# A change to a kernel

A Trainium2 kernel in raw Bass. Each change is traced through the code before it is run; then its result is given, and at the end why.

## The inputs

From the reference program:

~~~python
kernel_name = 'mk_dlrm_tower_d1_rec_r8_0fd68d'
~~~

The reference program's inputs, by name, type and shape:

~~~text
dense_ctx: float32 [512, 16]
ids: int32 [512, 32]
tbl_0: float32 [1000, 64]
tbl_1: float32 [1000, 64]
tbl_2: float32 [1000, 64]
tbl_3: float32 [12500, 64]
tbl_4: float32 [125000, 64]
tbl_5: float32 [12500, 64]
tbl_6: float32 [12500, 64]
tbl_7: float32 [1250, 64]
tbl_8: float32 [12500, 64]
tbl_9: float32 [12500, 64]
tbl_10: float32 [12500, 64]
tbl_11: float32 [12500, 64]
tbl_12: float32 [12500, 64]
tbl_13: float32 [12500, 64]
tbl_14: float32 [125000, 64]
tbl_15: float32 [1000, 64]
tbl_16: float32 [1000, 64]
tbl_17: float32 [12500, 64]
tbl_18: float32 [1250, 64]
tbl_19: float32 [12500, 64]
tbl_20: float32 [1250, 64]
tbl_21: float32 [12500, 64]
tbl_22: float32 [12500, 64]
tbl_23: float32 [1250, 64]
tbl_24: float32 [12500, 64]
tbl_25: float32 [1000, 64]
tbl_26: float32 [1000, 64]
tbl_27: float32 [1000, 64]
tbl_28: float32 [1000, 64]
tbl_29: float32 [1000, 64]
tbl_30: float32 [12500, 64]
tbl_31: float32 [12500, 64]
W_top1: float32 [512, 512]
b_top1: float32 [512]
W_top2: float32 [512, 256]
b_top2: float32 [256]
W_top3: float32 [256, 1]
L0_rec_kernel: float32 [64, 496, 64]
~~~

## The kernel

This version passes the check below.

~~~python
import concourse.bass as bass
from concourse import mybir
from contextlib import ExitStack
F32 = mybir.dt.float32
F32R = mybir.dt.float32r
I32 = mybir.dt.int32
MULT = mybir.AluOpType.mult
ADD = mybir.AluOpType.add
SUB = mybir.AluOpType.subtract
IS_EQUAL = mybir.AluOpType.is_equal
NOT_EQUAL = mybir.AluOpType.not_equal
COPY = mybir.ActivationFunctionType.Copy
RELU = mybir.ActivationFunctionType.Relu
P = 128
FEATURES, EMB, BATCH = 32, 64, 512
BTILES = BATCH // P
COUPLES = FEATURES // 2
TABLE_ROWS = (1000, 1000, 1000, 12500, 125000, 12500, 12500, 1250, 12500, 12500, 12500, 12500, 12500, 12500,
              125000, 1000, 1000, 12500, 1250, 12500, 1250, 12500, 12500, 1250, 12500, 1000, 1000, 1000, 1000,
              1000, 12500, 12500)
DUPLICATED = 4
HOT_COUPLES = (0, 2)
GATHERED = tuple(k for k in range(COUPLES) if k not in HOT_COUPLES)
EARLY_FEATURES = [j for j in range(DUPLICATED) if j // 2 in GATHERED]
ITEMS = [("feature", j) for j in EARLY_FEATURES] + [("couple", k) for k in GATHERED if 2 * k >= DUPLICATED]
HOT = 2 * len(HOT_COUPLES)
HOT_ROWS = 1000
HOT_CHUNKS = 8
HOT_PARTS = HOT_ROWS // HOT_CHUNKS
HOT_FEATURES = [n for n in range(FEATURES) if TABLE_ROWS[n] == HOT_ROWS][:HOT]
COLD_FEATURES = [n for n in range(FEATURES) if n not in HOT_FEATURES]
ORDER = [HOT_FEATURES[2 * HOT_COUPLES.index(k) + h] if k in HOT_COUPLES else
         COLD_FEATURES[2 * GATHERED.index(k) + h] for k in range(COUPLES) for h in range(2)]
TILES = [(j, m) for j in range(1, FEATURES) for m in range((j + 1) // 2)]
NTILES = len(TILES)
ROUND = 4
ROUNDS = NTILES // ROUND
STEPS = NTILES // 2
CHUNK = 16
CHUNKS = NTILES // CHUNK
CHUNK_ROUNDS = CHUNK // ROUND
BLOCK_ROUNDS = P // (2 * ROUND)
BLOCKS = ROUNDS // BLOCK_ROUNDS
STRIP = 32
PAIRS = FEATURES * (FEATURES - 1) // 2
DENSE = 16
H1, H2 = 512, 256
H1T, H2T = H1 // P, H2 // P
AHEAD = 6
EARLY = 4
HOT_AHEAD = 0
PRO = "H0 K0 H1 A0 h2 A1 X0 g2 M0 K1 X1 H3 M1 A2 A3"
PROA = "T0 T1 K0 T2 T3 P0 P1 X0 P2 K1 X1 P3"
PROP = "L0 L1 T0 L2 C0 T1 C1 L3"
STEP0 = 2
POOL_FROM = 10
LAG_FROM = 3
TABLE_SLOTS = 4
X_SLOTS = 4
M_SLOTS = 6
HOT_SLOTS = 16
K_SLOTS = 3
PROD_SLOTS = 4
BIL_SLOTS = 3
def first_tile(j):
    return j // 2 * ((j + 1) // 2)
def item_step(n):
    kind, i = ITEMS[n]
    j = i if kind == "feature" else 2 * i
    last = i if kind == "feature" else 2 * i + 1
    slot_free = -(-first_tile(max(0, last - M_SLOTS + 1)) // 2)
    ahead = max(0, first_tile(j) - (EARLY if kind == "feature" else AHEAD)) // 2
    return max(slot_free, ahead, item_step(n - 1) + 1 if n else 0)
def items_of(k):
    return [n for n, (kind, i) in enumerate(ITEMS) if (i // 2 if kind == "feature" else i) == k]
def copies_before(n):
    return sum(kind == "couple" for kind, _ in ITEMS[:n])
def hot_step(k):
    slot_free = -(-first_tile(max(0, 2 * k + 2 - M_SLOTS)) // 2)
    return max(slot_free, (first_tile(2 * k) - HOT_AHEAD) // 2)
def position(f):
    return 2 * HOT_COUPLES[f // 2] + f % 2
def chunk_round(q):
    return max(0, CHUNK_ROUNDS * q - 5)
def high_round(q):
    return max(q > 1, chunk_round(q) - 3)
def z_row(tile, second):
    r = tile // ROUND
    return r // BLOCK_ROUNDS, STRIP * (tile % ROUND) + 2 * (r % BLOCK_ROUNDS) + second
def build(nc, ids, ids_hot, tables, kpairs, dense_rows, w1, b1, w2, b2, w3, out):
    items_at, hot_at, chunks_at, high_at = {}, {}, {}, {}
    for n in range(len(ITEMS)):
        items_at.setdefault(item_step(n), []).append(n)
    for k in HOT_COUPLES:
        hot_at.setdefault(hot_step(k), []).append(k)
    for q in range(CHUNKS):
        chunks_at.setdefault(chunk_round(q), []).append(q)
        high_at.setdefault(high_round(q), []).append(q)
    uses = [("hot", k) for k in HOT_COUPLES] + [("tiles", g) for g in range(STEPS)]
    bil_slot = {use: n % BIL_SLOTS for n, use in enumerate(uses)}
    before = {use: uses[n - BIL_SLOTS] for n, use in enumerate(uses) if n >= BIL_SLOTS}
    ctx = ExitStack()
    with ctx:
        def sb(name, shape, dt=F32):
            return ctx.enter_context(nc.sbuf_tensor(name, shape, dt))
        def sem(name):
            return ctx.enter_context(nc.semaphore(name))
        ids_sb = sb("ids_sb", [P, BTILES, FEATURES], I32)
        x_rows = sb("x_rows", [P, X_SLOTS, BTILES, 2 * EMB])
        hot_row = sb("hot_row", [P, HOT_CHUNKS])
        hot_table = sb("hot_table", [P, TABLE_SLOTS, HOT_CHUNKS, 2, EMB], F32R)
        one_hot = sb("one_hot", [P, HOT_SLOTS - 4, BATCH], F32R)
        ident = sb("ident", [P, P])
        x_t = sb("x_t", [P, COUPLES, BATCH])
        x_split = sb("x_split", [P, 2, 2, BATCH], F32R)
        moving = sb("moving", [P, M_SLOTS, 2, BATCH], F32R)
        k_raw = sb("k_raw", [P, 2, CHUNK // 2 * P])
        k_split = sb("k_split", [P, 2, 2, CHUNK // 2 * P], F32R)
        k_st = sb("k_st", [P, K_SLOTS, CHUNK, P], F32R)
        prod = sb("prod", [P, PROD_SLOTS, 2, BATCH])
        pick = sb("pick", [P, 2 * STRIP - 2])
        late = sb("late", [P, 3, BLOCKS, BATCH])
        z_t = late[:, 0, :, :]
        dense_sb = late[:, 1, :, :]
        w1_sb = late[:, 2, :, :]
        b1_sb = sb("b1_sb", [P, H1T])
        w2_sb = sb("w2_sb", [P, H1T, H2])
        b2_sb = sb("b2_sb", [P, H2T])
        w3_sb = sb("w3_sb", [P, H2T])
        y_sb = sb("y_sb", [1, BATCH])
        early = late[:, :, :, :].rearrange("p a b n -> p (a b) n")
        hot_ids = early[:, 0:HOT, :].bitcast(I32)
        hot_raw = early[:, HOT:2 * HOT, :].rearrange("p f (c e) -> p f c e", e=EMB)
        one_hots = [one_hot[0:HOT_PARTS, i, :] for i in range(HOT_SLOTS - 4)] + [
            x_split[0:HOT_PARTS, i // 2, i % 2, :] for i in range(4)]
        h2_t = prod[:, 0, :, :]
        h1_t = prod[:, 1:3, :, :].rearrange("p a b n -> p (a b) n")
        bil = ctx.enter_context(nc.psum_tensor("bil", [P, BIL_SLOTS, 2, BATCH], F32))
        z_ps = ctx.enter_context(nc.psum_tensor("z_ps", [P, BATCH], F32))
        t_ps = ctx.enter_context(nc.psum_tensor("t_ps", [P, BATCH], F32))
        ids_in = sem("ids_in")
        weights_in = sem("weights_in")
        zeroed = sem("zeroed")
        pick_zeroed = sem("pick_zeroed")
        ident_ready = sem("ident_ready")
        pick_ready = sem("pick_ready")
        gathered = [[sem(f"gathered{i}_{h}") for h in range(2)] for i in range(X_SLOTS)]
        rows_numbered = sem("rows_numbered")
        hot_in = [sem(f"hot_in{f}") for f in range(HOT)]
        hot_high = sem("hot_high")
        hot_low = sem("hot_low")
        hot_made = sem("hot_made")
        hot_used = sem("hot_used")
        hot_added = sem("hot_added")
        hot_ready = sem("hot_ready")
        transposed = sem("transposed")
        x_high = sem("x_high")
        x_low = sem("x_low")
        x_ready = sem("x_ready")
        x_copied = sem("x_copied")
        k_in = [sem(f"k_in{i}") for i in range(2)]
        k_high = sem("k_high")
        k_low = sem("k_low")
        k_low_late = sem("k_low_late")
        k_placed = [sem(f"k_placed{i}") for i in range(K_SLOTS)]
        bil_done = sem("bil_done")
        prod_done = sem("prod_done")
        summed = sem("summed")
        z_copied = sem("z_copied")
        h1_sum = sem("h1_sum")
        h1_ready = sem("h1_ready")
        h2_sum = sem("h2_sum")
        h2_ready = sem("h2_ready")
        y_sum = sem("y_sum")
        y_ready = sem("y_ready")
        y_out = sem("y_out")
        block = ctx.enter_context(nc.Block())
        @block.gpsimd
        def _(pool):
            pool.wait_ge(zeroed, 1)
            nc.gpsimd.affine_select(out=ident[:, :], in_=ident[:, :], compare_op=NOT_EQUAL, fill=1.0,
                                    base=0, pattern=[[-1, P]], channel_multiplier=1).then_inc(ident_ready, 1)
            nc.gpsimd.iota(hot_row[0:HOT_PARTS, :], pattern=[[1, HOT_CHUNKS]], base=0,
                           channel_multiplier=HOT_CHUNKS,
                           allow_small_or_imprecise_dtypes=True).then_inc(rows_numbered, 1)
            pool.wait_ge(ids_in, 16)
            for n, k in enumerate(GATHERED):
                if n >= X_SLOTS:
                    pool.wait_ge(transposed, items_of(GATHERED[n - X_SLOTS])[-1] + 1)
                for half in range(2):
                    for c in range(BTILES):
                        nc.gpsimd.indirect_dma_start(
                            x_rows[:, n % X_SLOTS, c, half * EMB:(half + 1) * EMB], None, tables[2 * k + half],
                            bass.IndirectOffsetOnAxis(ap=ids_sb[:, c, 2 * k + half:2 * k + half + 1], axis=0),
                        ).then_inc(gathered[n % X_SLOTS][half], 16)
            for q in range(POOL_FROM, CHUNKS):
                pool.wait_ge(k_high, q + 1)
                nc.gpsimd.tensor_tensor(k_split[:, q % 2, 1, :], k_raw[:, q % 2, :],
                                        k_split[:, q % 2, 0, :].bitcast(F32), SUB).then_inc(k_low_late, 1)
        @block.sync
        def _(sp):
            sp.dma_start(ids_sb[:, :, :], ids).then_inc(ids_in, 16)
            def load_hot(f):
                sp.dma_start(hot_ids[0:HOT_PARTS, f, :],
                             ids_hot[f:f + 1, :].broadcast_to([HOT_PARTS, BATCH])).then_inc(hot_in[f], 16)
                sp.dma_start(hot_raw[0:HOT_PARTS, f, :, :],
                             tables[position(f)].rearrange("(p c) e -> p c e", c=HOT_CHUNKS)).then_inc(hot_in[f], 16)
            for f in range(HOT):
                load_hot(f)
                if f == 1:
                    sp.dma_start(k_raw[:, 0, :], kpairs[0, :, :]).then_inc(k_in[0], 16)
            sp.dma_start(k_raw[:, 1, :], kpairs[1, :, :]).then_inc(k_in[1], 16)
            half = CHUNK // 2
            for q in range(CHUNKS):
                if q == K_SLOTS:
                    sp.wait_ge(hot_low, HOT)
                    sp.wait_ge(hot_made, HOT_CHUNKS * HOT)
                    for dst, src in ((dense_sb, dense_rows), (w1_sb, w1), (b1_sb[:, :], b1),
                                     (w2_sb[:, :, :], w2), (b2_sb[:, :], b2), (w3_sb[:, :], w3)):
                        sp.dma_start(dst, src).then_inc(weights_in, 16)
                sp.wait_ge(k_high, q + 1)
                if q < POOL_FROM:
                    sp.wait_ge(k_low, q + 1)
                else:
                    sp.wait_ge(k_low_late, q - POOL_FROM + 1)
                if q + 2 < CHUNKS:
                    sp.dma_start(k_raw[:, q % 2, :], kpairs[q + 2, :, :]).then_inc(k_in[q % 2], 16)
                if q >= K_SLOTS:
                    sp.wait_ge(bil_done, (q - K_SLOTS + 1) * CHUNK // 2)
                for tiles in range(2):
                    for part in range(2):
                        sp.dma_start(
                            k_st[part * EMB:(part + 1) * EMB, q % K_SLOTS, tiles * half:(tiles + 1) * half, :].bitcast(F32),
                            k_split[tiles * EMB:(tiles + 1) * EMB, q % 2, part, :].bitcast(F32).rearrange(
                                "p (t n) -> p t n", t=half),
                        ).then_inc(k_placed[q % K_SLOTS], 16)
            sp.wait_ge(y_ready, 1)
            sp.dma_start(out, y_sb[:, :]).then_inc(y_out, 16)
            sp.wait_ge(y_out, 16)
        @block.scalar
        def _(act):
            def split_k(q):
                act.wait_ge(k_in[q % 2], 16 * (q // 2 + 1))
                if q >= 2:
                    act.wait_ge(k_placed[(q - 2) % K_SLOTS], 64 * ((q - 2) // K_SLOTS + 1))
                nc.scalar.activation(k_split[:, q % 2, 0, :], k_raw[:, q % 2, :], COPY).then_inc(k_high, 1)
            def split_table(f):
                act.wait_ge(hot_in[f], 32)
                if f >= TABLE_SLOTS:
                    act.wait_ge(hot_used, HOT_CHUNKS * (f - TABLE_SLOTS + 1))
                nc.scalar.activation(hot_table[0:HOT_PARTS, f % TABLE_SLOTS, :, 0, :], hot_raw[0:HOT_PARTS, f, :, :],
                                     COPY).then_inc(hot_high, 1)
            def wait_for_slot(j):
                last = j - M_SLOTS
                if last >= 0 and first_tile(last + 1) > 0:
                    act.wait_ge(bil_done, (first_tile(last + 1) - 1) // 2 + 1)
                if last >= 0 and last // 2 in HOT_COUPLES:
                    act.wait_ge(hot_added, 2 * HOT_COUPLES.index(last // 2) + last % 2 + 1)
            def prepare_hot(f):
                j = position(f)
                slot = bil_slot["hot", j // 2]
                act.wait_ge(hot_used, HOT_CHUNKS * (f + 1))
                wait_for_slot(j)
                for part in range(2):
                    for copy in range(2):
                        last = nc.scalar.activation(
                            moving[copy * EMB:(copy + 1) * EMB, j % M_SLOTS, part, :],
                            bil[part * EMB:(part + 1) * EMB, slot, f % 2, :], COPY)
                last.then_inc(hot_ready, 1)
            def prepare_feature(n):
                j = ITEMS[n][1]
                rows = slice(j % 2 * EMB, (j % 2 + 1) * EMB)
                act.wait_ge(transposed, n + 1)
                wait_for_slot(j)
                nc.scalar.activation(moving[:, j % M_SLOTS, 0, :], t_ps[:, :], COPY).then_inc(x_high, 1)
                act.wait_ge(x_low, n + 1)
                nc.scalar.activation(x_t[rows, j // 2, :], t_ps[rows, :], COPY).then_inc(x_ready, 1)
            def prepare_couple(n):
                k = ITEMS[n][1]
                act.wait_ge(transposed, n + 1)
                s = n % 2
                if n >= 2 and ITEMS[n - 2][0] == "couple":
                    act.wait_ge(x_copied, 2 * copies_before(n - 2) + 2)
                nc.scalar.activation(x_split[:, s, 0, :], t_ps[:, :], COPY).then_inc(x_high, 1)
                for feature in range(2):
                    wait_for_slot(2 * k + feature)
                    rows = slice(feature * EMB, (feature + 1) * EMB)
                    for part in range(2):
                        if part == 0:
                            act.wait_ge(x_high, n + 1)
                        else:
                            act.wait_ge(x_low, n + 1)
                        for copy in range(2):
                            last = nc.scalar.activation(
                                moving[copy * EMB:(copy + 1) * EMB, (2 * k + feature) % M_SLOTS, part, :],
                                x_split[rows, s, part, :].bitcast(F32), COPY)
                    last.then_inc(x_copied, 1)
                    if feature == 0:
                        nc.scalar.activation(x_t[:, k, :], t_ps[:, :], COPY).then_inc(x_ready, 1)
            ops = {"T": split_table, "K": split_k, "P": prepare_hot, "X": prepare_feature}
            for op in PROA.split():
                ops[op[0]](int(op[1:]))
            for g in range(STEP0, STEPS):
                if g % 2 == 0:
                    for q in high_at.get(g // 2, []):
                        if q > 1:
                            split_k(q)
                for n in items_at.get(g, []):
                    if ITEMS[n][0] == "feature":
                        prepare_feature(n)
                    else:
                        prepare_couple(n)
            act.wait_ge(weights_in, 16 * 6)
            for n in range(H1T):
                act.wait_ge(h1_sum, n + 1)
                nc.scalar.activation(h1_t[:, n, :], bil[:, n // 2, n % 2, :], RELU,
                                     bias=b1_sb[:, n:n + 1]).then_inc(h1_ready, 1)
            for n in range(H2T):
                act.wait_ge(h2_sum, n + 1)
                nc.scalar.activation(h2_t[:, n, :], bil[:, 2, n, :], RELU, bias=b2_sb[:, n:n + 1]).then_inc(h2_ready, 1)
            act.wait_ge(y_sum, 1)
            nc.scalar.activation(y_sb[:, :], t_ps[0:1, :], COPY).then_inc(y_ready, 1)
        @block.vector
        def _(dve):
            nc.vector.memset(ident[:, :], 0.0).then_inc(zeroed, 1)
            nc.vector.memset(pick[:, :], 0.0).then_inc(pick_zeroed, 1)
            dve.wait_ge(pick_zeroed, 1)
            nc.vector.memset(pick[0:EMB, STRIP - 2:STRIP - 1], 1.0)
            nc.vector.memset(pick[EMB:P, STRIP - 1:STRIP], 1.0).then_inc(pick_ready, 1)
            def split_k(q):
                dve.wait_ge(k_high, q + 1)
                nc.vector.tensor_tensor(k_split[:, q % 2, 1, :], k_raw[:, q % 2, :],
                                        k_split[:, q % 2, 0, :].bitcast(F32), SUB).then_inc(k_low, 1)
            def make_hot(f, half=None):
                if half != 1:
                  dve.wait_ge(hot_high, f + 1)
                  nc.vector.tensor_tensor(hot_table[0:HOT_PARTS, f % TABLE_SLOTS, :, 1, :], hot_raw[0:HOT_PARTS, f, :, :],
                                        hot_table[0:HOT_PARTS, f % TABLE_SLOTS, :, 0, :].bitcast(F32), SUB).then_inc(hot_low, 1)
                if f == 0:
                    dve.wait_ge(rows_numbered, 1)
                for c in {None: range(HOT_CHUNKS), 0: range(4), 1: range(4, 8)}[half]:
                    made = f * HOT_CHUNKS + c
                    if made >= HOT_SLOTS:
                        dve.wait_ge(hot_used, made - HOT_SLOTS + 1)
                    nc.vector.tensor_scalar(one_hots[made % HOT_SLOTS], hot_ids[0:HOT_PARTS, f, :],
                                            hot_row[0:HOT_PARTS, c:c + 1], None, IS_EQUAL).then_inc(hot_made, 1)
            def add_hot(f):
                j = position(f)
                rows = slice(j % 2 * EMB, (j % 2 + 1) * EMB)
                dve.wait_ge(hot_ready, f + 1)
                nc.vector.tensor_tensor(x_t[rows, j // 2, :], moving[EMB:P, j % M_SLOTS, 0, :].bitcast(F32),
                                        moving[EMB:P, j % M_SLOTS, 1, :].bitcast(F32), ADD).then_inc(hot_added, 1)
            def split_x(n):
                kind, i = ITEMS[n]
                dve.wait_ge(x_high, n + 1)
                parts = moving[:, i % M_SLOTS, :, :] if kind == "feature" else x_split[:, n % 2, :, :]
                nc.vector.tensor_tensor(parts[:, 1, :], t_ps[:, :], parts[:, 0, :].bitcast(F32),
                                        SUB).then_inc(x_low, 1)
            starts = {first_tile(2 * m + 2) - 1 for m in range(COUPLES)}
            def multiply(g):
                dve.wait_ge(bil_done, g + 1)
                if g >= PROD_SLOTS:
                    dve.wait_ge(summed, (g - PROD_SLOTS) // 2 + 1)
                for tile in (2 * g, 2 * g + 1):
                    m = TILES[tile][1]
                    if tile in starts:
                        if m in GATHERED:
                            dve.wait_ge(x_ready, items_of(m)[-1] + 1)
                        else:
                            dve.wait_ge(hot_added, 2 * HOT_COUPLES.index(m) + 2)
                slot = bil_slot["tiles", g]
                ma, mb = TILES[2 * g][1], TILES[2 * g + 1][1]
                if mb == ma + 1:
                    nc.vector.tensor_tensor(prod[:, g % PROD_SLOTS, :, :], bil[:, slot, :, :],
                                            x_t[:, ma:ma + 2, :], MULT).then_inc(prod_done, 1)
                else:
                    nc.vector.tensor_tensor(prod[:, g % PROD_SLOTS, 0, :], bil[:, slot, 0, :],
                                            x_t[:, ma, :], MULT)
                    nc.vector.tensor_tensor(prod[:, g % PROD_SLOTS, 1, :], bil[:, slot, 1, :],
                                            x_t[:, mb, :], MULT).then_inc(prod_done, 1)
            def finish_block(g):
                dve.wait_ge(summed, BLOCK_ROUNDS * (g + 1))
                if g == 0:
                    dve.wait_ge(weights_in, 16 * 6)
                nc.vector.tensor_tensor(z_t[:, g, :], z_ps[:, :], dense_sb[:, g, :], ADD).then_inc(z_copied, 1)
            ops = {"H": make_hot, "K": split_k, "A": add_hot, "X": split_x, "M": multiply, "h": lambda f: make_hot(f, 0), "g": lambda f: make_hot(f, 1)}
            for op in PRO.split():
                ops[op[0]](int(op[1:]))
            for g in range(STEP0, STEPS):
                if g % 2 == 0:
                    for q in chunks_at.get(g // 2, []):
                        if 1 < q < POOL_FROM:
                            split_k(q)
                for n in items_at.get(g, []):
                    if n < LAG_FROM:
                        split_x(n)
                if g % (2 * BLOCK_ROUNDS) == 2 and g > 2:
                    finish_block(g // (2 * BLOCK_ROUNDS) - 1)
                multiply(g)
                for n in items_at.get(g, []):
                    if n >= LAG_FROM:
                        split_x(n)
            finish_block(BLOCKS - 1)
        @block.tensor
        def _(pe):
            def wait_for_banks(*use):
                kind, n = before.get(use, (None, None))
                if kind == "tiles":
                    pe.wait_ge(prod_done, n + 1)
                if kind == "hot":
                    pe.wait_ge(hot_ready, 2 * HOT_COUPLES.index(n) + 2)
            def look_up(f):
                pe.wait_ge(hot_low, f + 1)
                slot = bil_slot["hot", HOT_COUPLES[f // 2]]
                if f % 2 == 0:
                    wait_for_banks("hot", HOT_COUPLES[f // 2])
                for c in range(HOT_CHUNKS):
                    made = f * HOT_CHUNKS + c
                    pe.wait_ge(hot_made, made + 1)
                    nc.tensor.matmul(
                        bil[:, slot, f % 2, :], hot_table[0:HOT_PARTS, f % TABLE_SLOTS, c, :, :].rearrange("p a e -> p (a e)"),
                        one_hots[made % HOT_SLOTS], start=(c == 0), stop=(c == HOT_CHUNKS - 1),
                    ).then_inc(hot_used, 1)
            def transpose(n):
                kind, i = ITEMS[n]
                k = i // 2 if kind == "feature" else i
                slot = GATHERED.index(k) % X_SLOTS
                for half in [i % 2] if kind == "feature" else [0, 1]:
                    pe.wait_ge(gathered[slot][half], 16 * BTILES * (GATHERED.index(k) // X_SLOTS + 1))
                if n >= 1:
                    pe.wait_ge(x_ready, n)
                for c in range(BTILES):
                    if kind == "feature":
                        for copy in range(2):
                            last = nc.tensor.matmul(
                                t_ps[copy * EMB:(copy + 1) * EMB, c * P:(c + 1) * P],
                                x_rows[:, slot, c, i % 2 * EMB:(i % 2 + 1) * EMB], ident[:, :],
                                tile_position=(0, copy * EMB))
                    else:
                        last = nc.tensor.transpose(t_ps[:, c * P:(c + 1) * P], x_rows[:, slot, c, :], ident[:, :])
                last.then_inc(transposed, 1)
            def contract(g):
                slot = bil_slot["tiles", g]
                wait_for_banks("tiles", g)
                for t in range(2):
                    tile = 2 * g + t
                    j = TILES[tile][0]
                    for part in range(2):
                        last = nc.tensor.matmul(
                            bil[:, slot, t, :], k_st[:, tile // CHUNK % K_SLOTS, tile % CHUNK, :],
                            moving[:, j % M_SLOTS, part, :], start=(part == 0), stop=(part == 1))
                last.then_inc(bil_done, 1)
            def step(g):
                if g % (CHUNK // 2) == 0:
                    q = g // (CHUNK // 2)
                    pe.wait_ge(k_placed[q % K_SLOTS], 64 * (q // K_SLOTS + 1))
                for j in sorted({TILES[2 * g][0], TILES[2 * g + 1][0]}):
                    if first_tile(j) >= 2 * g:
                        if j // 2 in HOT_COUPLES:
                            pe.wait_ge(hot_ready, 2 * HOT_COUPLES.index(j // 2) + j % 2 + 1)
                        elif j < DUPLICATED:
                            pe.wait_ge(x_low, ITEMS.index(("feature", j)) + 1)
                        else:
                            pe.wait_ge(x_copied, 2 * copies_before(ITEMS.index(("couple", j // 2))) + j % 2 + 1)
                contract(g)
            def sum_round(r):
                g, s = r // BLOCK_ROUNDS, r % BLOCK_ROUNDS
                pe.wait_ge(prod_done, 2 * r + 2)
                if s == 0 and g >= 1:
                    pe.wait_ge(z_copied, g)
                for c in range(ROUND):
                    last = nc.tensor.matmul(
                        z_ps[c * STRIP:(c + 1) * STRIP, :],
                        pick[:, STRIP - 2 - 2 * s:2 * STRIP - 2 - 2 * s],
                        prod[:, (2 * r + c // 2) % PROD_SLOTS, c % 2, :],
                        start=(s == 0), stop=(s == BLOCK_ROUNDS - 1), tile_position=(0, c * STRIP))
                last.then_inc(summed, 1)
            pe.wait_ge(ident_ready, 1)
            pe.wait_ge(pick_ready, 1)
            ops = {"L": look_up, "T": transpose, "C": step}
            for op in PROP.split():
                ops[op[0]](int(op[1:]))
            for g in range(STEP0, STEPS):
                r = g // 2
                for n in items_at.get(g, []):
                    transpose(n)
                step(g)
                if g % 2 == 1 and r >= 1:
                    sum_round(r - 1)
            sum_round(ROUNDS - 1)
            pe.wait_ge(weights_in, 16 * 6)
            pe.wait_ge(z_copied, BLOCKS - 1)
            for n in range(H1T):
                cols = slice(n * P, (n + 1) * P)
                for g in range(BLOCKS - 1):
                    nc.tensor.matmul(bil[:, n // 2, n % 2, :], w1_sb[:, g, cols], z_t[:, g, :],
                                     start=(g == 0), stop=False)
            pe.wait_ge(z_copied, BLOCKS)
            for n in range(H1T):
                nc.tensor.matmul(bil[:, n // 2, n % 2, :], w1_sb[:, BLOCKS - 1, n * P:(n + 1) * P],
                                 z_t[:, BLOCKS - 1, :], start=False, stop=True).then_inc(h1_sum, 1)
            for n in range(H1T):
                pe.wait_ge(h1_ready, n + 1)
                for m in range(H2T):
                    last = nc.tensor.matmul(bil[:, 2, m, :], w2_sb[:, n, m * P:(m + 1) * P], h1_t[:, n, :],
                                            start=(n == 0), stop=(n == H1T - 1))
                    if n == H1T - 1:
                        last.then_inc(h2_sum, 1)
            for m in range(H2T):
                pe.wait_ge(h2_ready, m + 1)
                last = nc.tensor.matmul(t_ps[0:1, :], w3_sb[:, m:m + 1], h2_t[:, m, :],
                                        start=(m == 0), stop=(m == H2T - 1))
            last.then_inc(y_sum, 1)
def kernel(**inputs):
    import numpy as np
    import concourse.bacc as bacc
    from concourse.bass_utils import run_bass_kernel_spmd
    first, second = np.triu_indices(FEATURES, k=1)
    number = {(int(i), int(j)): n for n, (i, j) in enumerate(zip(first, second))}
    def pair(tile, h):
        j, m = TILES[tile]
        if 2 * m + h == j:
            return PAIRS, False
        a, b = ORDER[2 * m + h], ORDER[j]
        return number[min(a, b), max(a, b)], b < a
    weight = np.asarray(inputs["L0_rec_kernel"])
    both = np.concatenate([weight.transpose(1, 0, 2), weight.transpose(1, 2, 0), np.zeros((1, EMB, EMB), weight.dtype)])
    pairs = [pair(t, h) for t in range(NTILES) for h in range(2)]
    padded = both[[2 * PAIRS if n == PAIRS else n + PAIRS * turned for n, turned in pairs]].transpose(1, 0, 2)
    kpairs = padded.reshape(EMB, CHUNKS, 2, CHUNK // 2 * P).transpose(1, 2, 0, 3).reshape(
        CHUNKS, P, CHUNK // 2 * P)
    w1 = np.asarray(inputs["W_top1"])
    row_of = np.full((BLOCKS, P), PAIRS)
    for t in range(NTILES):
        for h in range(2):
            row_of[z_row(t, h)] = pair(t, h)[0]
    dense_of = np.full((BLOCKS, P), DENSE)
    paddings = [z_row(t, 1) for t, (j, m) in enumerate(TILES) if 2 * m + 1 == j]
    for d, at in enumerate(paddings):
        row_of[at], dense_of[at] = PAIRS + d, d
    w1_rows = w1[row_of]
    dense = np.asarray(inputs["dense_ctx"]).T
    dense_rows = np.concatenate([dense, np.zeros((1, BATCH), dense.dtype)], axis=0)[dense_of]
    ids = np.asarray(inputs["ids"])[:, ORDER]
    arrays = {
        "ids": ids.reshape(BTILES, P, FEATURES).transpose(1, 0, 2),
        "ids_hot": ids[:, [position(f) for f in range(HOT)]].T,
        **{f"tbl_{n}": np.asarray(inputs[f"tbl_{n}"]) for n in range(FEATURES)},
        "kpairs": kpairs,
        "dense_rows": dense_rows.transpose(1, 0, 2),
        "w1": w1_rows.transpose(1, 0, 2),
        "b1": np.asarray(inputs["b_top1"]).reshape(H1T, P).T,
        "w2": np.asarray(inputs["W_top2"]).reshape(H1T, P, H2).transpose(1, 0, 2),
        "b2": np.asarray(inputs["b_top2"]).reshape(H2T, P).T,
        "w3": np.asarray(inputs["W_top3"]).reshape(H2T, P).T,
    }
    nc = bacc.Bacc("TRN2", target_bir_lowering=False, num_devices=1)
    aps = {}
    for name in list(arrays):
        array = np.ascontiguousarray(arrays.pop(name))
        arrays[name + "_dram"] = array
        aps[name] = nc.dram_tensor(name + "_dram", array.shape, mybir.dt.from_np(array.dtype),
                                   kind="ExternalInput").ap()
    out = nc.dram_tensor("out_dram", (BATCH, 1), F32, kind="ExternalOutput").ap()
    build(nc, aps["ids"], aps["ids_hot"], [aps[f"tbl_{n}"] for n in ORDER], aps["kpairs"], aps["dense_rows"],
          aps["w1"], aps["b1"], aps["w2"], aps["b2"], aps["w3"], out.rearrange("b o -> o b"))
    result = run_bass_kernel_spmd(nc, [arrays], core_ids=[0])
    return result.results[0]["out_dram"]
~~~

## The check

Each version is built for the chip and then run in the instruction-level simulator with its race detector on. The run must end, and the outputs must be finite and agree with the reference within bounds. A version can fail by a data race, a semaphore race, a deadlock, NaN or inf, wrong values, a read of memory that it has not written, or a refusal by the build. The simulator fills memory that was never written with NaN and refuses most reads of bytes that still belong to an earlier tile. The race detector takes semaphore waits and drains, with what follows from them, as order. Queue order serves between TensorE's matmuls and transposes, except in the row-tile case below; on another engine it does not order a compute instruction's write after an earlier compute instruction's read, whatever the distance. It also counts as data races, when nothing orders them, two engines on one PSUM bank and 32-partition quadrant, reads included; two matmuls from different row tiles of one tiling mode into one bank and quadrant; and two Pool instructions in which different Q7 cores both read or both write the same 16 partitions, the cores being counted from each operand's start partition. A wait on an engine's compute instruction covers its earlier compute instructions. Most reads of SBUF or PSUM bytes last written under another tensor's name are refused, padding included.

## Change 1, to the kernel above

~~~diff
--- before.py
+++ after.py
@@ -49,10 +49,10 @@
 AHEAD = 6
 EARLY = 4
 HOT_AHEAD = 0
-PRO = "H0 K0 H1 A0 h2 A1 X0 g2 M0 K1 X1 H3 M1 A2 A3"
-PROA = "T0 T1 K0 T2 T3 P0 P1 X0 P2 K1 X1 P3"
-PROP = "L0 L1 T0 L2 C0 T1 C1 L3"
-STEP0 = 2
+PRO = "H0 K0 H1 A0 h2 A1 X0 g2 h3 X1 M0 g3 K1 M1 A2 A3 X2 M2"
+PROA = "T0 T1 K0 T2 T3 P0 K1 P1 X0 P2 X1 P3 K2 X2"
+PROP = "L0 L1 T0 L2 C0 T1 C1 C2 L3 T2"
+STEP0 = 3
 POOL_FROM = 10
 LAG_FROM = 3
 TABLE_SLOTS = 4
@@ -137,6 +137,8 @@
         h1_t = prod[:, 1:3, :, :].rearrange("p a b n -> p (a b) n")
         bil = ctx.enter_context(nc.psum_tensor("bil", [P, BIL_SLOTS, 2, BATCH], F32))
         z_ps = ctx.enter_context(nc.psum_tensor("z_ps", [P, BATCH], F32))
+        def hot_bank(f):
+            return z_ps[:, :] if f == HOT - 1 else bil[:, bil_slot["hot", HOT_COUPLES[f // 2]], f % 2, :]
         t_ps = ctx.enter_context(nc.psum_tensor("t_ps", [P, BATCH], F32))
         ids_in = sem("ids_in")
         weights_in = sem("weights_in")
@@ -258,14 +260,13 @@
                     act.wait_ge(hot_added, 2 * HOT_COUPLES.index(last // 2) + last % 2 + 1)
             def prepare_hot(f):
                 j = position(f)
-                slot = bil_slot["hot", j // 2]
                 act.wait_ge(hot_used, HOT_CHUNKS * (f + 1))
                 wait_for_slot(j)
                 for part in range(2):
                     for copy in range(2):
                         last = nc.scalar.activation(
                             moving[copy * EMB:(copy + 1) * EMB, j % M_SLOTS, part, :],
-                            bil[part * EMB:(part + 1) * EMB, slot, f % 2, :], COPY)
+                            hot_bank(f)[part * EMB:(part + 1) * EMB, :], COPY)
                 last.then_inc(hot_ready, 1)
             def prepare_feature(n):
                 j = ITEMS[n][1]
@@ -297,7 +298,7 @@
                     last.then_inc(x_copied, 1)
                     if feature == 0:
                         nc.scalar.activation(x_t[:, k, :], t_ps[:, :], COPY).then_inc(x_ready, 1)
-            ops = {"T": split_table, "K": split_k, "P": prepare_hot, "X": prepare_feature}
+            ops = {"T": split_table, "K": split_k, "P": prepare_hot, "X": lambda n: (prepare_feature if ITEMS[n][0] == "feature" else prepare_couple)(n)}
             for op in PROA.split():
                 ops[op[0]](int(op[1:]))
             for g in range(STEP0, STEPS):
@@ -408,17 +409,16 @@
                 if kind == "tiles":
                     pe.wait_ge(prod_done, n + 1)
                 if kind == "hot":
-                    pe.wait_ge(hot_ready, 2 * HOT_COUPLES.index(n) + 2)
+                    pe.wait_ge(hot_ready, min(HOT - 1, 2 * HOT_COUPLES.index(n) + 2))
             def look_up(f):
                 pe.wait_ge(hot_low, f + 1)
-                slot = bil_slot["hot", HOT_COUPLES[f // 2]]
                 if f % 2 == 0:
                     wait_for_banks("hot", HOT_COUPLES[f // 2])
                 for c in range(HOT_CHUNKS):
                     made = f * HOT_CHUNKS + c
                     pe.wait_ge(hot_made, made + 1)
                     nc.tensor.matmul(
-                        bil[:, slot, f % 2, :], hot_table[0:HOT_PARTS, f % TABLE_SLOTS, c, :, :].rearrange("p a e -> p (a e)"),
+                        hot_bank(f), hot_table[0:HOT_PARTS, f % TABLE_SLOTS, c, :, :].rearrange("p a e -> p (a e)"),
                         one_hots[made % HOT_SLOTS], start=(c == 0), stop=(c == HOT_CHUNKS - 1),
                     ).then_inc(hot_used, 1)
             def transpose(n):
~~~

### Trace

1. The diff, hunk by hunk.
- Hunk 1: PRO, PROA and PROP are reordered and extended, and STEP0 goes from 2 to 3. DVE gains h3/g3, X2, M2; ACT moves K1 and gains K2, X2; PE gains C2 ahead of L3, and T2.
- Hunk 2: `hot_bank(f)` gives z_ps for f = 3 and the old `bil` bank otherwise.
- Hunk 3: prepare_hot reads `hot_bank(f)`; its local `slot` goes.
- Hunk 4: the ACT op "X" dispatches to prepare_feature or prepare_couple.
- Hunk 5: the bank wait becomes `min(HOT - 1, ...)`, and look_up writes `hot_bank(f)`.

2. Numbers. GATHERED is 1,3,4,..,15. ITEMS begin (feature 2), (feature 3), (couple 3), (couple 4). first_tile(1..8) = 0,1,2,4,6,9,12,16. item_step gives 0, 1, 2, 5. `bil` slots: hot couple 0 uses 0, hot couple 2 uses 1, tiles 0,1,2,3 use 2,0,1,2. Positions of f = 0..3 are 0,1,4,5.

3. Does STEP0 = 3 drop or repeat any work of g = 2? PE's g = 2 did transpose(2) and step(2), now T2 and C2. `sum_round` begins at g = 3 either way. ACT's g = 2 did split_k(2), since high_round(2) = 1, then prepare_couple(2), now K2 X2. DVE's g = 2 did split_x(2) and multiply(2), now X2 M2; chunk_round(2) = 3, so split_k(2) stays at g = 6. Nothing is lost or doubled, and each engine's increments on x_high, x_low, k_high and transposed keep their index order.

4. Are h3 and g3 a full H3? `make_hot(3, 0)` does the low split and c = 0..3; `make_hot(3, 1)` does c = 4..7. hot_made reaches 28 and then 32, after g2 has brought it to 24, so the count still names the right chunk.

5. Walk for deadlock, first half. DVE H0 K0 H1 needs ACT T0 T1 K0, which need only loads. A0 needs P0, which needs hot_used 8 from L0. ACT's K1 now sits before P1: `act.wait_ge(k_in[q % 2], 16 * (q // 2 + 1))` asks 16 of k_in[1], whose load SP issues unconditionally before its q loop. P1 needs hot_used 16, given by L1 with hot_made 16. h2 waits hot_used 1..4. A1 needs P1. X0 needs ACT X0, which needs T0, which needs only a gather. g2 waits hot_used 5..8. h3 waits hot_high 4 and hot_used 9..12, all from L1. These close.

6. Second half. DVE X1 waits x_high 2. ACT reaches X1 after P2, which needs hot_used 24: L2 needs hot_made 24, already given by g2. ACT X1 then needs T1, which follows C0. C0 needs k_placed[0] 64, hot_ready 2 and x_low 1, all earlier. T1 needs x_ready 1 from ACT X0. M0 needs bil_done 1 and hot_added 2. g3 waits hot_used 13..16. K1 needs k_high 2. M1 needs C1, which waits hot_ready 2 and x_low 2, and tile 3 (m = 1) needs x_ready 2 from ACT X1. A2 needs P2. A3 needs P3, thus L3, behind C2.

7. C2 ahead of L3 is the sensitive spot: does C2 wait for something only L3 can give? The old threshold 4 would have been a cycle. Now `min(HOT - 1, 2 * 1 + 2)` is 3, and step(2) has j = 4, asking hot_ready 3. P2 gives that. L3 then needs hot_low 4 and hot_made 32, both before M1 on DVE. P3, A3 follow. For couple 0 the min yields 2, unchanged.

8. Is threshold 3 enough to protect the banks? Slot 1 now holds only f = 2 in half 0; the third hot_ready follows ACT's four reads of it. Half 1 is untouched before tile 5. Tiles 3 take slot 2 after prod_done 1. No overwrite of a pending read results.

9. K2 and X2 in ACT's prologue. K2 waits k_in[0] 32 and k_placed[0] 64. SP issues kpairs[2] after k_high 1 and k_low 1, then the four placements of chunk 0; none waits on later ACT work. X2 waits transposed 3. T2 needs both halves of gathered slot 1 and `pe.wait_ge(x_ready, n)` = 2. Its feature 6 waits hot_added 1; feature 7 waits bil_done 1 and hot_added 2. Both are long given. It waits x_low 3, and DVE X2 comes after A3, which needs only P3. M2 then needs bil_done 3 from C2. No cycle.

10. Does x_split, which doubles as one-hot slots 12..15, collide? g3 writes made 28..31 there, after hot_used 13..16. L3 reads them. prepare_couple(2) writes `x_split[:, s, 0, :]` with s = 0 after transposed 3, and T2 follows L3 on PE. The Trainium skill's tensor engine page says matmuls start and complete in program order, so L3's reads are finished. DVE's low write comes after x_high 3. The same tensor name is kept.

11. Is z_ps safe for f = 3? Who touches it first: L3, with start at c = 0, 512 fp32 columns, one bank, 128 output partitions. ACT P3 reads it after hot_used 32, so the bytes are written. The next writer is sum_round(0) at g = 3, after step(3). Step(3) has tiles 6,7 of j = 5, first_tile(5) = 6 >= 6, so `pe.wait_ge(hot_ready, 2 * 1 + 1 + 1)` = 4 covers ACT's reads. Its four matmuls start with s == 0, which clears each quadrant's bits as the PSUM page describes, so L3's sums are not added to. They use row tile 0 with full K, and the hot_ready wait also stands between them and L3. The first DVE read of z_ps is finish_block(0), far later. During P3 the PE writes only t_ps (T2), or sits at step(3).

12. DVE reads in M2: tiles 4,5 have m = 0,1, so `x_t[:, ma:ma + 2, :]` reads couples 0 and 1. hot_added 2 and x_ready 2 were waited in M0 and M1. prod slot 2 is new. Couple 2 (tile 8, g = 4) waits hot_added 4. t_ps: T2 overwrites it after x_ready 2, whose ACT reads followed x_low 2, so both readers are finished; no DVE and ACT read overlaps in X2, since ACT's later t_ps read follows x_low 3.

13. The hot staging in `late`: at q = 3 SP overwrites `hot_raw`, after hot_low 4 and hot_made 32; DVE's finish_block overwrites `hot_ids`, after `weights_in`. These cover DVE's split and the moved g3 reads. ACT's raw reads precede hot_high, which precedes hot_low. Closed.

14. Legality. `hot_bank(f)[part * EMB:(part + 1) * EMB, :]` slices a 2-D pattern, the same kind of repeated slicing as `z_t[:, g, :]`. Starts 0 and 64, fp32, PSUM read by ACT, written by PE. No use of the removed `slot` remains in either function. `bil_slot` and `z_ps` exist before any call. Memory use does not grow.

15. Weighing: no fault was met. The riskiest new access is L3's borrowing of z_ps, closed by step(3)'s hot_ready 4 ahead of sum_round(0); next is C2 ahead of L3, closed by threshold 3. The forecast is that the version ends with correct values.

Verdict before the run: it passes the check (chance of passing: 95 in 100).

### Result

The version passed the check.

## Why change 1 passed

A near version deadlocked:

~~~text
DeadlockException: Deadlock detected!
simulate(): machine quiescent with 21 timeline(s) still parked — deadlock:
  core 0 I-1521: parked on SemWait { wait: SyncWait { sync_type: semaphore, id: 124, ant_name: Some("hot_ready"), wait_mode: sem_ge_imm, wait_value: Some(4), wait_reg: None }, receive_overhead_ns: 29 }
  core 0 I-181: parked on SemWait { wait: SyncWait { sync_type: semaphore, id: 125, ant_name: Some("transposed"), wait_mode: sem_ge_imm, wait_value: Some(3), wait_reg: None }, receive_overhead_ns: 8 }
[cut]
~~~

From that version to this one:

~~~diff
--- before.py
+++ after.py
@@ -138,4 +138,6 @@
         bil = ctx.enter_context(nc.psum_tensor("bil", [P, BIL_SLOTS, 2, BATCH], F32))
         z_ps = ctx.enter_context(nc.psum_tensor("z_ps", [P, BATCH], F32))
+        def hot_bank(f):
+            return z_ps[:, :] if f == HOT - 1 else bil[:, bil_slot["hot", HOT_COUPLES[f // 2]], f % 2, :]
         t_ps = ctx.enter_context(nc.psum_tensor("t_ps", [P, BATCH], F32))
         ids_in = sem("ids_in")
@@ -259,5 +261,4 @@
             def prepare_hot(f):
                 j = position(f)
-                slot = bil_slot["hot", j // 2]
                 act.wait_ge(hot_used, HOT_CHUNKS * (f + 1))
                 wait_for_slot(j)
@@ -266,5 +267,5 @@
                         last = nc.scalar.activation(
                             moving[copy * EMB:(copy + 1) * EMB, j % M_SLOTS, part, :],
-                            bil[part * EMB:(part + 1) * EMB, slot, f % 2, :], COPY)
+                            hot_bank(f)[part * EMB:(part + 1) * EMB, :], COPY)
                 last.then_inc(hot_ready, 1)
             def prepare_feature(n):
@@ -409,8 +410,7 @@
                     pe.wait_ge(prod_done, n + 1)
                 if kind == "hot":
-                    pe.wait_ge(hot_ready, 2 * HOT_COUPLES.index(n) + 2)
+                    pe.wait_ge(hot_ready, min(HOT - 1, 2 * HOT_COUPLES.index(n) + 2))
             def look_up(f):
                 pe.wait_ge(hot_low, f + 1)
-                slot = bil_slot["hot", HOT_COUPLES[f // 2]]
                 if f % 2 == 0:
                     wait_for_banks("hot", HOT_COUPLES[f // 2])
@@ -419,5 +419,5 @@
                     pe.wait_ge(hot_made, made + 1)
                     nc.tensor.matmul(
-                        bil[:, slot, f % 2, :], hot_table[0:HOT_PARTS, f % TABLE_SLOTS, c, :, :].rearrange("p a e -> p (a e)"),
+                        hot_bank(f), hot_table[0:HOT_PARTS, f % TABLE_SLOTS, c, :, :].rearrange("p a e -> p (a e)"),
                         one_hots[made % HOT_SLOTS], start=(c == 0), stop=(c == HOT_CHUNKS - 1),
                     ).then_inc(hot_used, 1)
~~~

The tight spot is `C2` ahead of `L3` in `PROP`. Tiles use 2 takes `bil` slot 1, the slot of hot couple 2, so `contract(2)` must wait until that slot has been read.

In the near version this wait was `pe.wait_ge(hot_ready, 2 * HOT_COUPLES.index(n) + 2)`, that is 4. The fourth increment comes from `prepare_hot(3)`, which waits for `hot_used` 32. The last eight of those come from `look_up(3)`, behind C2 on the same engine. That is a cycle, and the message fits it. One instruction is parked on `hot_ready` 4, which both C2's bank wait and DVE's A3 ask for. One is parked on `transposed` 3, which fits Pool's wait before it gathers the sixth couple, an increment that T2 behind C2 would give. ACT cannot be at X2, since it stands earlier, at P3, on `hot_used` 32.

`min(HOT - 1, 2 * HOT_COUPLES.index(n) + 2)` makes the threshold 3, which P2 meets. It is sound only because `hot_bank(3)` is `z_ps`: slot 1 then holds feature 2 alone. With feature 3 left in half 1, L3 would overwrite tile 5 (not run).

The loan of `z_ps` ends in time: step(3) waits for `hot_ready` 4 for j = 5, and `sum_round(0)` follows it on PE. The deciding rule comes from the code: a queue cannot pass a wait whose increment needs a later instruction of that queue.

On a chip. No chip run of this version is shown, and a pass in the simulator leaves that open.

The trace in hindsight. The forecast was right. Step 7 decided it: it asked whether C2 waits for something only L3 gives, and found threshold 3 in place of 4. Steps 8 and 11 closed the two sides of that choice, the slot 1 contents and the return of `z_ps`.

Step 5 is false in one clause: "h3 waits hot_high 4 and hot_used 9..12, all from L1". L1 gives only `hot_used` 9..12; `hot_high` 4 comes from ACT's T3, which stands before P0, so the wait still closes.

The recounted bank slots, item steps and thresholds agree with the code. The pass settles, for the checker, the reuse of `z_ps` and of the `x_split` one-hot slots.

To carry over. When an instruction on an in-order queue is moved ahead of another, check whether its bank wait counts increments that the later one must cause. If the threshold is lowered, check that the buffer then holds only what the lower count covers, and that a borrowed bank is read before its next writer.
